# A change to a kernel

A Trainium2 kernel in raw Bass. Each change is traced through the code before it is run; then its result is given, and at the end why.

## The inputs

From the reference program:

~~~python
kernel_name = 'mk_seq_preln_d2_jaxref_r8_1499e8'
~~~

The reference program's inputs, by name, type and shape:

~~~text
L0_attn_hidden_states: float32 [4, 1024, 128]
L0_attn_wq: float32 [128, 128]
L0_attn_bq: float32 [128]
L0_attn_wk: float32 [128, 128]
L0_attn_bk: float32 [128]
L0_attn_wv: float32 [128, 128]
L0_attn_bv: float32 [128]
L0_attn_wo: float32 [128, 128]
L0_attn_bo: float32 [128]
L0_attn_wfq: float32 [128, 128]
L0_attn_bfq: float32 [128]
L0_attn_wfg: float32 [128, 128]
L0_attn_bfg: float32 [128]
L0_attn_up: float32 [16, 1, 8]
L0_attn_uz: float32 [16, 1, 8]
L0_ffn_gate_w: float32 [64, 128]
L0_ffn_gate_b: float32 [64]
L0_ffn_w1: float32 [64, 88, 128]
L0_ffn_w2: float32 [64, 128, 88]
L0_ffn_w3: float32 [64, 88, 128]
L0_ffn_ws1: float32 [176, 128]
L0_ffn_ws2: float32 [128, 176]
L0_ffn_ws3: float32 [176, 128]
L1_attn_ln1_g: float32 [128]
L1_attn_ln1_b: float32 [128]
L1_attn_wq: float32 [128, 128]
L1_attn_wk: float32 [128, 128]
L1_attn_wv: float32 [128, 128]
L1_attn_wo: float32 [128, 128]
L1_attn_bo: float32 [128]
L1_attn_ln2_g: float32 [128]
L1_attn_ln2_b: float32 [128]
L1_attn_w_ff1: float32 [128, 512]
L1_attn_b_ff1: float32 [512]
L1_attn_w_ff2: float32 [512, 128]
L1_attn_b_ff2: float32 [128]
L1_attn_w_d: float32 [128, 128]
L1_attn_b_d: float32 [128]
L1_ffn_router_w: float32 [8, 128]
L1_ffn_gate_w: float32 [8, 128, 256]
L1_ffn_gate_b: float32 [8, 256]
L1_ffn_up_w: float32 [8, 128, 256]
L1_ffn_up_b: float32 [8, 256]
L1_ffn_down_w: float32 [8, 256, 128]
L1_ffn_down_b: float32 [8, 128]
~~~

## The kernel

This version passes the check below. Parts that the changes do not touch are left out, as marked.

~~~python
from contextlib import ExitStack, contextmanager
import concourse.bass as bass
from concourse import mybir
F32 = mybir.dt.float32
F32R = mybir.dt.float32r
BF16 = mybir.dt.bfloat16
I32 = mybir.dt.int32
U32 = mybir.dt.uint32
ALU = mybir.AluOpType
ACT = mybir.ActivationFunctionType
X_AXIS = mybir.AxisListType.X
P = 128
D = 128
B, S = 4, 1024
NT = B * S // P
TB = S // P
H0, DH0 = 16, 8
GH = 4
NG = H0 // GH
R = 32
EPS = 1e-5
START = 1
E1, F1 = 8, 256
LS = 2
TPS = (2 * B * S // LS - E1) // P + E1
SLOT = D + 2
# ... lines 27 to 33 left out
    def __init__(self, eng, sem, base=0, alone=False):
        self.eng, self.sem, self.base, self.alone, self.n = eng, sem, base, alone, 0
    def done(self, ins):
        ins.then_inc(self.sem, 1)
        self.n += 1
    def settle(self):
        self.eng.wait_ge(self.sem, self.base + self.n)
        if self.alone:
            stand_alone(self.eng)
    def do(self, ins):
        self.done(ins)
        self.settle()
def project_batches(nc, t, sem, ps):
    ctx = ExitStack()
    with ctx:
        def sb(name, shape, dt=F32):
            return ctx.enter_context(nc.sbuf_tensor(name, shape, dt))
# ... lines 51 to 55 left out
        stats = sb("stats", [P, NT, 6])
        mv = sb("mv", [P, NT, 2])
        rstd = sb("rstd", [P, NT])
# ... lines 59 to 62 left out
        cT = sb("cT", [P, S])
# ... lines 64 to 69 left out
        X, qkv, gco, tp = t["X"], t["qkv"], t["gco"], t["tp"]
# ... lines 71 to 73 left out
        st_own, init, fin, rst, trd, turned, xts = (sem("p1_" + n) for n in (
            "stat_steps", "dve_first_steps", "coefficients", "rstd_ready", "xn_ready", "xn_turned", "xn_copied"))
# ... lines 76 to 79 left out
        block = ctx.enter_context(nc.Block())
        STAT_STEPS, FIN_STEPS = TB + 2, 6
# ... lines 82 to 181 left out
            def turned_rows(b):
                for c in range(2):
                    a.wait_ge(turned, 2 * b + c + 1)
                    a.activation(xT[:, b % 2, c * 512:(c + 1) * 512], tp[:, c * 512:(c + 1) * 512],
                                 ACT.Copy).then_inc(xts, 1)
# ... lines 187 to 207 left out
            def turn(b):
                for i in range(TB):
                    if i % (TB // 2) == 0:
                        e.wait_ge(trd, 2 * b + i // (TB // 2) + 1)
                    last = e.transpose(tp[:, i * P:(i + 1) * P], xn[:, b % 2, i, :], t["ident_sb"][:])
                    if i % (TB // 2) == TB // 2 - 1:
                        last.then_inc(turned, 1)
# ... lines 215 to 257 left out
    tmp = scaled[:].rearrange("p t (h d) -> p t h d", h=GH)
# ... lines 259 to 290 left out
    def __init__(self, events, after=None, b=None):
        self.events, self.after = sorted(events, key=lambda x: x[0]), after
# ... lines 293 to 315 left out
def attend(nc, t, sem, ps):
    ctx = ExitStack()
    with ctx:
        def sb(name, shape, dt=F32):
            return ctx.enter_context(nc.sbuf_tensor(name, shape, dt))
        STEPS = 16
# ... lines 322 to 330 left out
        mx, rowmax = sb("mx", [P, GH, TB, 2]), sb("rowmax", [P, GH, TB])
# ... lines 332 to 335 left out
        att = t["att"]
        qrow, krow, vaug, zeros = (t[n] for n in ("qrow", "krow", "vaug", "zeros"))
        pool_own = t["rows_steps"]
# ... lines 339 to 344 left out
        block = ctx.enter_context(nc.Block())
# ... lines 346 to 361 left out
        ALL, EARLY, LATE = range(STEPS), range(LEAD), range(LEAD, STEPS)
        FIRST = [(-40 + 0.1 * i, "QQKK"[i], 0, i % 2) for i in range(4)] + maxima(0, ALL)\
# ... lines 364 to 391 left out
        for r in (first_ring, batch0, ring_of(1, False, False)):
            assert all(x[1] == "X" for x in r.events[-Ring.BANKS:])
        def batches(eng, body):
            body(0, True, False)
            with eng.Fori(1, B - 1) as b:
                body(b, False, False)
            body(B - 1, False, True)
        @block.sync
# ... lines 400 to 405 stand in the diff
            assert PADS * PAD_ROWS * P == SLOT_ROWS and PADS == 2 * B * NG and SLOT_ROWS >= LS * SET_ROWS
            pads = t["pads"][:].rearrange("p n d -> p (n d)")
            def pad(n):
                sp.dma_start(slots[:, bass.ds(n * (PAD_ROWS * SLOT), PAD_ROWS * SLOT)], pads)\
                    .then_inc(zeroed, 16)
            W = zeros.shape[1]
# ... lines 412 to 442 left out
        def _(e):
            def event(b, ring, n):
# ... lines 445 to 447 left out
                bank = tp[ring.bank(n)]
# ... lines 449 to 477 left out
                else:
                    e.wait_ge(pool_own, (b * NG + u + 1) * POOL_STEPS)
                    src = {"Q": qrow, "K": krow}[kind]
# ... lines 481 to 485 left out
            def score_step(b, n, first):
                g, hf, kt, pair = n // 32, n // 16 % 2, n // 2 % 8, n % 2
# ... lines 488 to 537 left out
        def _(a):
            def operands(b, ring, n):
# ... lines 540 to 542 left out
                if kind == "M":
                    if ring.after is not None and (ring is not batch0 or u >= 2):
                        a.wait_ge(m_in, (b * NG + u - 1) * 16 * GH)
                    a.activation(mT[u % 2][:], bank[0:GH * 2 * TB, 0:P], ACT.Copy).then_inc(m_copied, 1)
                else:
                    dst = {"Q": qT, "K": kT}[kind][u % NG]
                    a.activation(dst[:, c * 512:(c + 1) * 512], bank[:], ACT.Copy).then_inc(qk_copied, 1)
            def context(b, u):
                a.wait_ge(pv_done, b * BS + 8 * (u + 1))
                a.activation(ctxT[u % 2][:], ctxp[:], ACT.Copy).then_inc(half_copied, 1)
            def body(b, first, last):
# ... lines 554 to 573 left out
        def _(dve):
# ... lines 575 to 583 left out
            def event(b, ring, n):
                _, kind, u, at = ring.events[n]
                bank = tp[ring.bank(n)]
                if kind == "C":
                    dve.wait_ge(tp_full, ring.full(n))
                    v = bank[:].rearrange("p (i h r) -> p i h r", i=4, h=GH)
                    dve.reciprocal(rden[:, u % 2], v[:, :, :, DH0]).then_inc(dve_c, 1)
                    dve.wait_ge(dve_c, b * 2 * NG + u + 1)
                    g, hf = u // 2 % NG, u % 2
                    tiles = bass.ds(b * TB + (4 * hf if u >= 0 else -4), 4)
                    o = att[:, tiles, g * R:(g + 1) * R].rearrange("p i (h d) -> p i h d", h=GH)
                    dve.tensor_tensor(o, v[:, :, :, 0:DH0],
                                      rden[:, u % 2].unsqueeze(3).broadcast_to([P, 4, GH, DH0]),
                                      ALU.mult).then_inc(tp_free, 1)
                elif kind == "X":
                    dve.wait_ge(tp_full, ring.full(n))
                    h, i, c = at
                    dve.reduce_max(mx[:, h, i, c:c + 1], bank[:], X_AXIS).then_inc(tp_free, 1)
                    if at == LAST_ROWS:
                        row_maxima(b, u, ring, n)
            def body(b, first, last):
                ring = ring_of(b, first, last)
                for n in range(len(ring.events)):
                    event(b, ring, n)
# ... lines 608 to 610 left out
CH = 4
NC = NT // CH
E0, K0, CAP, I0 = 64, 6, 64, 88
SI = 2 * I0
ROW = 2 * D
N_TOK = B * S
def chunks(eng, body):
    body(0, 0, True, False)
    with eng.Fori(0, NC // 2 - 1) as c2:
        for i in range(2):
            body(2 * c2 + 1 + i, (1 + i) % 2, False, False)
    body(NC - 1, 1, False, True)
def normalise_chunk(dve, out, src, mv, c):
    for k in range(CH):
        tile = c * CH + k
        last = dve.tensor_scalar(out[:, k, :], src[:, tile, :], mv[:, 0, bass.ds(tile, 1)],
                                 mv[:, 1, bass.ds(tile, 1)], ALU.subtract, ALU.mult)
    return last
def finish_stats(dve, s, stats, mv, tmp, n):
    s.done(dve.tensor_tensor(mv[:, 0, :], stats[:, :, 1], stats[:, :, 4], ALU.add))
    s.done(dve.tensor_tensor(tmp[:, 0, :], stats[:, :, 1], stats[:, :, 4], ALU.subtract))
    s.do(dve.tensor_tensor(tmp[:, 1, :], stats[:, :, 2], stats[:, :, 5], ALU.add))
    s.done(dve.tensor_scalar(mv[:, 0, :], mv[:, 0, :], 0.5, None, ALU.mult))
    s.done(dve.tensor_scalar(tmp[:, 1, :], tmp[:, 1, :], 1.0 / D, EPS, ALU.mult, ALU.add))
    s.do(dve.scalar_tensor_tensor(out=tmp[:, 0, :], in0=tmp[:, 0, :], scalar=0.25, in1=tmp[:, 0, :],
# ... lines 636 to 744 stand in the diff
        sel, rep, mask = sb("sel", [P, CH, E0]), sb("rep", [P, CH, E0]), sb("mask", [P, CH, E0])
        top = sb("top", [P, CH, 8])
        keyrow = sb("keyrow", [P, CH, E0])
# ... lines 748 to 884 stand in the diff
                for k in range(CH):
                    s.done(dve.max(top[:, k, :], sel[:, k, :]))
                s.settle()
# ... lines 888 to 942 stand in the diff
        def sb(name, shape, dt=F32):
            return ctx.enter_context(nc.sbuf_tensor(name, shape, dt))
        half = N_TOK // 2
        work = sb("work", [P, half])
        first = sb("firstk", [P, CAP])
        both = sb("bothk", [E0, 2 * CAP])
        both2 = sb("bothk2", [E0, 2 * CAP])
        found = sb("found", [E0, CAP])
        keys, slotv = t["keys"], t["slotv"]
        own, turned = sem("p5_dve_steps"), sem("p5_turned")
        block = ctx.enter_context(nc.Block())
        @block.sync
        def _(sp):
            for g in range(WB5):
                t["w5"]["load_up"](sp, g)
                t["w5"]["load_down"](sp, g)
# ... lines 959 to 965 stand in the diff
            t["w7"]["do_split"](pool)
        @block.vector
        def _(dve):
            s = Steps(dve, own)
# ... lines 970 to 979 left out
            dve.wait_ge(turned, 1)
# ... lines 981 to 988 left out
        def _(e):
            e.wait_ge(own, t["pick_steps"] - 5)
            e.transpose(ps[0][0:CAP, 0:E0], found[:], t["ident"][0:E0, 0:E0]).then_inc(turned, 1)
# ... lines 992 to 994 left out
def pick_weights(t, sb, sem):
    w = {"up": sb("w1b", [P, WB5, 2, EG5 * I0]), "down": sb("w2b", [I0, WB5, EG5 * D])}
    w["up_in"], w["down_in"] = ([sem(f"p6_{n}_weights_{i}") for i in range(WB5)] for n in ("up", "down"))
# ... lines 998 to 1006 left out
def routed_experts(nc, t, sem, ps):
    ctx = ExitStack()
    with ctx:
        def sb(name, shape, dt=F32):
            return ctx.enter_context(nc.sbuf_tensor(name, shape, dt))
        GT, EG = GT5, EG5
        NGR = E0 // EG
# ... lines 1014 to 1018 left out
        silu, hid = sb("silu5", [I0, 2, GT * P]), sb("hid5", [I0, 2, GT * P])
        sr = sb("scorerank", [P, NGR, GT, 2])
        dst, dsti = sb("dstf", [P, NGR * GT]), sb("dsti", [P, NGR * GT], I32)
        gth = [sem(f"p6_rows_in_{i}") for i in range(AHEAD)]
        sct = [sem(f"p6_rows_out_{i}") for i in range(YB)]
        turned, turned_sb, up, sil, hrd, down, own, yrd = (sem("p6_" + n) for n in (
            "turned", "turned_copied", "up_done", "silu_done", "hidden_ready", "down_done", "dve_steps",
            "y_ready"))
        block = ctx.enter_context(nc.Block())
        DVE_STEPS = EG + 4
# ... lines 1029 to 1031 left out
        def _(sp):
            for s in t["spent5"]:
                sp.sem_clear(s)
            for g in range(WB5, NGR):
                sp.wait_ge(up, g - WB5 + 1)
                t["w5"]["load_up"](sp, g)
                sp.wait_ge(down, g - WB5 + 1)
                t["w5"]["load_down"](sp, g)
        @block.gpsimd
        def _(pool):
# ... lines 1042 to 1047 left out
            def scatter(g):
                pool.wait_ge(own, (g + 1) * DVE_STEPS)
# ... lines 1050 to 1067 left out
            def turn(g):
                e.wait_ge(gth[g % AHEAD], came(g))
                if g >= 2:
                    e.wait_ge(turned_sb, g - 1)
                for k in range(GT):
                    last = e.transpose(ps[g % 2][:, k * P:(k + 1) * P], xg[:, g % AHEAD, k, 0:D], t["ident"][:])
                last.then_inc(turned, 1)
# ... lines 1075 to 1105 left out
            def turned_rows(g):
                a.wait_ge(turned, g + 1)
                a.activation(xT[:, g % 2, :], ps[g % 2][:], ACT.Copy).then_inc(turned_sb, 1)
# ... lines 1109 to 1155 left out
FF = 4 * D
KSCALE = DH1 ** -0.25
def expert_weights(nc, t, sb, sem):
    NF = F1 // P
# ... lines 1160 to 1162 left out
    w["down"] = sb("down7", [P, E1 * NF * D])
    w["loaded"], w["split_high"], w["split"] = (sem("w7_" + n) for n in ("loaded", "high_parts", "low_parts"))
# ... lines 1165 to 1185 left out
    shapes = {"wk": [P, D], "wqv": [P, 2 * D], "wo": [P, D], "bo": [P, D], "block32": [P, D], "ln": [P, 2]}
    w = {n: sb("l1_" + n, shape) for n, shape in shapes.items()}
    w["loaded"] = sem("p8_loaded")
# ... lines 1189 to 1195 left out
    ctx = ExitStack()
    with ctx:
        def sb(name, shape, dt=F32):
            return ctx.enter_context(nc.sbuf_tensor(name, shape, dt))
# ... lines 1200 to 1202 left out
        wk, wqv, wo, bo, lncol, block32, ld8 = (t["w8"][n] for n in ("wk", "wqv", "wo", "bo", "ln", "block32",
                                                                     "loaded"))
        LOADED = 16 * len(t["w8"]["transfers"])
# ... lines 1206 to 1215 left out
        stats, stats2 = sb("stats7", [P, NT, 6]), sb("stats8", [P, NT, 6])
        vrec = sb("vrec", [P, CH])
        ms, rv = sb("mean_var", [P, NT, 2]), sb("rdev", [P, 2, NT])
        X, XO, mr = t["X"], t["XO"], t["mr"]
        ld = [sem(f"p7_rows_loaded_{i}") for i in range(YB)]
        summed, xs, stat, own, rst, xo_r, h_r, biased = (sem("p7_" + n) for n in (
            "summed", "x_added", "stats", "dve_steps", "rstd_ready", "xo_normed", "h_normed", "xo_biased"))
        stat2, own2, rst2, q_own, k_own, added = (sem("p8_" + n) for n in (
            "stats", "stat_steps", "rstd_ready", "q_steps", "k_steps", "added"))
        turned, kmm, qvm, q_turned, e_turned, ctx_done, applied, projected = (sem("p8_" + n) for n in (
            "turned", "k_done", "qv_done", "q_turned", "exp_k_turned", "context_done", "applied",
            "projected"))
# ... lines 1228 to 1230 left out
        block = ctx.enter_context(nc.Block())
        Q_STEPS, K_STEPS, DEV_STEPS, MEAN_STEPS = 5, 4, CH + 3, TB + 1
        y = t["ybuf"].rearrange("(c k p s) d -> c p k (s d)", k=CH, p=P, s=K0)
        tiles = lambda c: slice(c * CH, (c + 1) * CH)
# ... lines 1235 to 1238 left out
        def _(sp):
            for c in range(NC):
                if c >= YB:
                    sp.wait_ge(summed, c - YB + 1)
                sp.dma_start(yk[:, c % YB, :, :], y[c]).then_inc(ld[c % YB], 16)
            for s in t["spent6"]:
                sp.sem_clear(s)
# ... lines 1246 to 1258 left out
                    pool.tensor_tensor(v, v, t["neg_half"][:, 0:2 * CH].rearrange("p (a k) -> p a k", a=2),
                                       ALU.pow).then_inc(rst, 1)
# ... lines 1261 to 1264 left out
                    pool.tensor_tensor(v, v, t["neg_half"][:, 0:TB], ALU.pow).then_inc(rst2, 1)
# ... lines 1266 to 1277 left out
            def turn(c):
                e.wait_ge(h_r, c + 1)
                if c >= 2:
                    e.wait_ge(q_copied, c - 1)
                for k in range(CH):
                    last = e.transpose(ps[4][:, k * P:(k + 1) * P], h[:, c % 2, k, :], t["ident"][:])
                last.then_inc(turned, 1)
# ... lines 1285 to 1313 left out
            def context(b):
                e.wait_ge(e_copied, b + 1)
                e.wait_ge(v_copied, (b + 1) * CB)
                for k in range(TB):
                    last = e.matmul(ps[5][:, 0:D], ktok[:, k, :], vtok[:, b % 2, k, :], start=(k == 0),
                                    stop=(k == TB - 1))
                last.then_inc(ctx_done, 1)
# ... lines 1321 to 1426 left out
            def normalise(c):
                dve.wait_ge(rst, c + 1)
                for k in range(CH):
                    tile = c * CH + k
                    last = dve.tensor_scalar(XO[:, tile, :], X[:, tile, :], ms[:, tile, 0:1],
                                             rv[:, 0, tile:tile + 1], ALU.subtract, ALU.mult)
                last.then_inc(xo_r, 1)
# ... lines 1434 to 1463 left out
            def context(b):
                s = Steps(dve, k_own, b * K_STEPS + 2)
                dve.wait_ge(ctx_done, b + 1)
                s.do(dve.reciprocal(krec[:], ksum[:]))
                s.done(dve.scalar_tensor_tensor(out=cmat[:], in0=ps[5][:, 0:D], scalar=krec[:],
                                                in1=block32[:], op0=ALU.mult, op1=ALU.mult))
# ... lines 1470 to 1505 left out
def feed_forward_weights(t, sb, sem):
    NF = FF // P
    shapes = {"wf1": [P, FF], "wf2": [P, NF, D], "wd": [P, D], "ln": [P, 2], "bf1": [P, NF], "bf2": [P, 1],
              "bd": [P, D]}
    w = {n: sb("ff_" + n, shape) for n, shape in shapes.items()}
    w["loaded"] = sem("p9_loaded")
# ... lines 1512 to 1518 left out
    shapes = {"rw": [P, E1], "before": [P, P], "ones": [P, P], "slot0": [P, CH * E1], "tok2": [P, NT],
              "tilenum": [P, TPS], "fills": [P, NT], "biases": [P, BROW * E1 // P]}
    w = {n: sb("moe_" + n, shape) for n, shape in shapes.items()}
    w["loaded"] = sem("p10_loaded")
# ... lines 1523 to 1528 left out
def feed_and_experts(nc, t, sem, ps):
    ctx = ExitStack()
    with ctx:
        def sb(name, shape, dt=F32):
            return ctx.enter_context(nc.sbuf_tensor(name, shape, dt))
        NF = FF // P
        W = 2 * F1
        RB, XB, YB = 4, 4, 8
# ... lines 1537 to 1540 left out
        LOADED = 16 * len(t["w9"]["transfers"])
        rw, before, ones, slot0, tok2, tilenum, fills, biases, ld10 = (t["w10"][n] for n in (
            "rw", "before", "ones", "slot0", "tok2", "tilenum", "fills", "biases", "loaded"))
        LOADED10 = 16 * len(t["w10"]["transfers"])
        w_high, w_low, w_down = (t["w7"][n] for n in ("high", "low", "down"))
        X, XO, mr = t["X"], t["XO"], t["mr"]
# ... lines 1547 to 1551 left out
        stats = sb("stats9", [P, NT, 6])
        rows = sb("slotrows", [P, RB, CH, SLOT])
        xfT = sb("xf7T", [P, CH * P])
        lg, mask, key = (sb(n, [P, NT, E1]) for n in ("lg7", "mask7", "key7"))
# ... lines 1556 to 1560 left out
        count, tiles, upto = sb("count7", [P, E1]), sb("tiles7", [P, E1]), sb("upto7", [P, E1])
# ... lines 1562 to 1568 left out
        mx, ex, den, pw = sb("mx7", [P, NT]), sb("ex7", [P, NT, E1]), sb("den7", [P, NT]), sb("pw7", [P, 2, NT])
        xg = sb("xg7", [P, XB, SLOT])
        xh, xl = sb("xh7", [P, 2, P], F32R), sb("xl7", [P, 2, P], F32R)
        sil, hid, hidT = (sb(n, [P, 2, F1]) for n in ("sil7", "hid7", "hidT7"))
        yo, dest = sb("yo7", [P, YB, D]), sb("dest7", [P, 2 * YB], I32)
        nrm, turned, hts, f1, gl, xoturned, xots, d1, xs, stat, own, rst, xb_r = (
            sem("p9_" + n) for n in (
                "normed", "turned", "turned_copied", "ff1_done", "gelu_done", "xo_turned", "xo_copied",
                "product_done", "x_added", "stats", "dve_steps", "rstd_ready", "x_biased"))
# ... lines 1578 to 1588 left out
        xturned, xhs, xls, up, sl, hd, hturned, hTs, dn, yo_r, dest_r = (sem("p11_" + n) for n in (
            "turned", "high", "low", "up_done", "silu_done", "hidden_ready", "hidden_turned", "hidden_copied",
            "down_done", "y_ready", "dest_ready"))
        yld = [sem(f"p12_pairs_in_{i}") for i in range(4)]
        first_r, both_r, st = (sem("p12_" + n) for n in ("first_added", "both_added", "stored"))
        block = ctx.enter_context(nc.Block())
# ... lines 1595 to 1653 left out
            def rstd(c):
                v = mr[:, c * CH:(c + 1) * CH, 1]
                pool.wait_ge(own, (c + 1) * MEAN_STEPS)
                pool.tensor_tensor(v, v, t["neg_half"][:, 0:CH], ALU.pow).then_inc(rst, 1)
# ... lines 1658 to 1691 left out
            def turn(c):
                e.wait_ge(nrm, c + 1)
                if c:
                    e.wait_ge(hts, c)
                for k in range(CH):
                    last = e.transpose(ps[0][:, k * P:(k + 1) * P], h[:, c % 2, k, :], t["ident"][:])
                last.then_inc(turned, 1)
# ... lines 1699 to 1894 left out
            def turned_rows(c):
                a.wait_ge(turned, c + 1)
                if c >= 2:
                    a.wait_ge(f1, (c - 1) * NF)
                a.activation(hT[:, c % 2, :], ps[0][:], ACT.Identity, bias=lncol[:, 1:2],
                             scale=lncol[:, 0:1]).then_inc(hts, 1)
# ... lines 1901 to 1905 left out
            def hidden(c):
                if c >= 2:
                    a.wait_ge(d1, c - 1)
                for n in range(NF):
                    a.wait_ge(f1, c * NF + n + 1)
                    a.activation(f[:, c % 2, n, :], ps[1 + n][:], ACT.Gelu_apprx_tanh,
                                 bias=bf1[:, n:n + 1]).then_inc(gl, 1)
# ... lines 1913 to 1964 left out
        def _(dve):
# ... lines 1966 to 2105 left out
            def hidden(n):
                dve.wait_ge(sl, n + 1)
                if n >= 2:
                    dve.wait_ge(hturned, n - 1)
                dve.tensor_tensor(hid[:, n % 2, :], sil[:, n % 2, :], ps[2 + n % 2][:, F1:2 * F1], ALU.mult)\
                    .then_inc(hd, 1)
# ... lines 2112 to 2116 left out
            def add_pairs(c):
                dve.wait_ge(wown, 16)
                dve.wait_ge(yld[c % 4], 16 * (c // 4 + 1))
                for a, done in ((0, first_r), (1, both_r)):
                    for k in range(CH):
# ... lines 2122 to 2124 left out
                        dve.scalar_tensor_tensor(out=X[:, tile, :], in0=yk[:, c % 4, k, a * D:(a + 1) * D],
                                                 scalar=pw[:, a, tile:tile + 1], in1=X[:, tile, :],
                                                 op0=ALU.mult, op1=ALU.add).then_inc(done, 1)
# ... lines 2128 to 2177 left out
def network(nc, t):
    with ExitStack() as ctx:
        def sb(name, shape, dt=F32, c=ctx):
            return c.enter_context(nc.sbuf_tensor(name, shape, dt))
        def sem(name):
            return ctx.enter_context(nc.semaphore(name))
        @contextmanager
        def passing():
            with ExitStack() as c:
                made = []
                def new(name):
                    made.append(c.enter_context(nc.semaphore(name)))
                    return made[-1]
                yield new, made
        psum = ctx.enter_context(nc.psum_tensor("psum", [P, 4096], F32))
        ps = [psum[:, i * 512:(i + 1) * 512] for i in range(8)]
# ... lines 2194 to 2197 left out
        ident = sb("ident", [P, P])
        t["X"] = sb("X", [P, NT, D])
        t["mv"], t["mr"] = sb("mv_all", [P, 2, NT]), sb("mean_rstd", [P, NT, 2])
        t["neg_half"] = sb("neg_half", [P, NT])
        t["rows_steps"] = sem("rows_built")
        t["stat_sem"], t["keys_in"] = sem("p3_stats"), sem("p4_keys_in")
# ... lines 2204 to 2209 stand in the diff
            with ExitStack() as c2:
                t["gco"] = sb("gco", [P, NT, 2, H0], F32, c2)
                attention_buffers(t, lambda n, shape, dt=F32: sb(n, shape, dt, c2), sem)
                with passing() as (own_sem, t["spent1"]):
                    project_batches(nc, t, own_sem, ps)
# ... lines 2215 to 2221 stand in the diff
            linear_weights, feed_forward_weights, router_weights))
        with ExitStack() as c:
            t["w7"]["raw"] = sb("gateup7", [P, E1, 2, F1], F32, c)
# ... lines 2225 to 2236 stand in the diff
            combine_and_attend(nc, t, own_sem, ps)
        feed_and_experts(nc, t, sem, ps)
def constants(np):
    u = np.arange(S, dtype=np.float64) - S // 2
    u2_low = np.mod(u * u, 128)
# ... lines 2242 to 2244 left out
    return {
# ... lines 2246 to 2251 left out
        "slot0": np.broadcast_to(np.tile(N_TOK // LS * np.arange(E1) + 1, CH), (P, CH * E1)).astype(np.float32),
# ... lines 2253 to 2257 left out
def kernel(**inputs):
# ... lines 2259 to 2291 left out
    t["rows"] = nc.dram_tensor("token_rows", (N_TOK, ROW), F32, kind="Internal").ap()
# ... lines 2293 to 2298 left out
~~~

## The check

Each version is built for the chip and then run in the instruction-level simulator with its race detector on. The run must end, and the outputs must be finite and agree with the reference within bounds. A version can fail by a data race, a semaphore race, a deadlock, NaN or inf, wrong values, a read of memory that it has not written, or a refusal by the build. The simulator fills memory that was never written with NaN and refuses most reads of bytes that still belong to an earlier tile.

## Change 1, to the kernel above

~~~diff
--- before.py
+++ after.py
@@ -400,6 +400,7 @@
         def _(sp):
             for s in t["spent1"]:
                 sp.sem_clear(s)
+            load_weights(sp, t["w4"])
             rows = t["ybuf"].rearrange("(p n) d -> p (n d)", p=P)
             slots = t["slots"].rearrange("(p n) d -> p (n d)", p=P)
             PADS = SLOT_ROWS // P // PAD_ROWS
@@ -636,109 +637,31 @@
                                   op0=ALU.mult, op1=ALU.mult))
     s.do(dve.tensor_tensor(mv[:, 1, :], tmp[:, 0, :], tmp[:, 1, :], ALU.add))
 STATS_STEPS = 7
-def output_projection(nc, t, sem, ps):
+def load_weights(sp, w):
+    for dst, src in w["transfers"]:
+        sp.dma_start(dst, src).then_inc(w["loaded"], 16)
+def gate_weights(t, sb, sem):
+    shapes = {"gw": [P, E0], "gb": [P, E0], "ws1": [P, SI], "ws3": [P, SI], "ws2": [I0, 2, D], "tokv": [P, NT],
+              "wo": [P, D], "bo": [P, D]}
+    w = {n: sb(n + "4", shape) for n, shape in shapes.items()}
+    w["loaded"] = sem("p4_loaded")
+    w["transfers"] = [(w["wo"][:], t["wo"]), (w["bo"][:], t["bo"].partition_broadcast(P)),
+                      (w["gw"][:], t["gate_wT"]), (w["ws1"][:], t["ws1T"]), (w["ws3"][:], t["ws3T"]),
+                      (w["ws2"][:], t["ws2T"]), (w["tokv"][:], t["tokv"]),
+                      (w["gb"][:], t["gate_b0"].partition_broadcast(P))]
+    return w
+def project_and_gate(nc, t, sem, ps):
     ctx = ExitStack()
     with ctx:
         def sb(name, shape, dt=F32):
             return ctx.enter_context(nc.sbuf_tensor(name, shape, dt))
-        wo, bo = sb("wo0", [P, D]), sb("bo0", [P, D])
-        ctile = sb("ctile", [P, 2, CH, D])
+        gw, gb, ws1, ws3, ws2, tokv, wo, bo, loaded = (t["w4"][n] for n in (
+            "gw", "gb", "ws1", "ws3", "ws2", "tokv", "wo", "bo", "loaded"))
+        LOADED = 16 * len(t["w4"]["transfers"])
+        XR = 3
         cT = sb("ctxTt", [P, 2, CH * P])
-        stats, tmp = sb("stats3", [P, NT, 6]), sb("tmp3", [P, 2, NT])
-        X, att, mv = t["X"], t["att"], t["mv"]
-        loaded, biased, taken, turned, turned_sb, proj, added, own, varr = (sem("p3_" + n) for n in (
-            "loaded", "x_biased", "ctx_taken", "turned", "turned_copied", "projected", "added",
-            "dve_steps", "var_ready"))
-        block = ctx.enter_context(nc.Block())
-        @block.sync
-        def _(sp):
-            for s in t["spent2"]:
-                sp.sem_clear(s)
-            for counter in (turned, added):
-                sp.sem_inc(counter, START)
-            sp.dma_start(wo[:], t["wo"]).then_inc(loaded, 16)
-            sp.dma_start(bo[:], t["bo"].partition_broadcast(P)).then_inc(loaded, 16)
-            load_weights(sp, t["w4"])
-        @block.gpsimd
-        def _(pool):
-            pool.wait_ge(loaded, 32)
-            with pool.Fori(0, NC) as c:
-                pool.tensor_tensor(X[:, bass.ds(c * CH, CH), :], X[:, bass.ds(c * CH, CH), :],
-                                   bo[:].unsqueeze(1).broadcast_to([P, CH, D]), ALU.add).then_inc(biased, 1)
-            pool.wait_ge(own, STATS_STEPS)
-            pool.tensor_tensor(mv[:, 1, :], mv[:, 1, :], t["neg_half"][:, 0:NT], ALU.pow).then_inc(varr, 1)
-            pool.wait_ge(varr, 1)
-        @block.scalar
-        def _(a):
-            def take(c, i):
-                a.activation(ctile[:, i, :, :], att[:, bass.ds(c * CH, CH), :], ACT.Copy).then_inc(taken, 1)
-            def body(c, i, first, last):
-                if not last:
-                    a.wait_ge(turned, START + c)
-                    take(c + 1, 1 - i)
-                a.wait_ge(turned, START + c + 1)
-                a.activation(cT[:, i, :], ps[i][:], ACT.Copy).then_inc(turned_sb, 1)
-            take(0, 0)
-            chunks(a, body)
-        @block.tensor
-        def _(e):
-            e.wait_ge(loaded, 32)
-            def turn(c, i):
-                e.wait_ge(taken, c + 1)
-                for k in range(CH):
-                    last = e.transpose(ps[i][:, k * P:(k + 1) * P], ctile[:, i, k, :], t["ident"][:])
-                last.then_inc(turned, 1)
-            def body(c, i, first, last_chunk):
-                if not last_chunk:
-                    turn(c + 1, 1 - i)
-                e.wait_ge(turned_sb, c + 1)
-                if not first:
-                    e.wait_ge(added, START + c - 1)
-                for k in range(CH):
-                    last = e.matmul(ps[2 + i][:, k * D:(k + 1) * D], cT[:, i, k * P:(k + 1) * P], wo[:],
-                                    start=True, stop=True)
-                last.then_inc(proj, 1)
-            turn(0, 0)
-            chunks(e, body)
-        @block.vector
-        def _(dve):
-            def statistics(c):
-                for k in range(CH):
-                    dve.bn_stats(stats[:, c * CH + k, :], X[:, c * CH + k, :]).then_inc(t["stat_sem"], 1)
-            def body(c, i, first, last):
-                dve.wait_ge(proj, c + 1)
-                dve.wait_ge(biased, c + 1)
-                xc = X[:, bass.ds(c * CH, CH), :]
-                dve.tensor_tensor(xc, xc, ps[2 + i][:].rearrange("p (k d) -> p k d", k=CH),
-                                  ALU.add).then_inc(added, 1)
-                if not first:
-                    dve.wait_ge(added, START + c)
-                    statistics(c - 1)
-            chunks(dve, body)
-            dve.wait_ge(added, START + NC)
-            statistics(NC - 1)
-            dve.wait_ge(t["stat_sem"], NT)
-            finish_stats(dve, Steps(dve, own), stats, mv, tmp, NT)
-def load_weights(sp, w):
-    for dst, src in w["transfers"]:
-        sp.dma_start(dst, src).then_inc(w["loaded"], 16)
-def gate_weights(t, sb, sem):
-    shapes = {"gw": [P, E0], "gb": [P, E0], "ws1": [P, SI], "ws3": [P, SI], "ws2": [I0, 2, D], "tokv": [P, NT]}
-    w = {n: sb(n, shape) for n, shape in shapes.items()}
-    w["loaded"] = sem("p4_loaded")
-    w["transfers"] = [(w["gw"][:], t["gate_wT"]), (w["ws1"][:], t["ws1T"]), (w["ws3"][:], t["ws3T"]),
-                      (w["ws2"][:], t["ws2T"]), (w["tokv"][:], t["tokv"]),
-                      (w["gb"][:], t["gate_b0"].partition_broadcast(P))]
-    return w
-def gate_and_shared(nc, t, sem, ps):
-    ctx = ExitStack()
-    with ctx:
-        def sb(name, shape, dt=F32):
-            return ctx.enter_context(nc.sbuf_tensor(name, shape, dt))
-        gw, gb, ws1, ws3, ws2, tokv, loaded = (t["w4"][n] for n in ("gw", "gb", "ws1", "ws3", "ws2", "tokv",
-                                                                    "loaded"))
-        LOADED = 16 * len(t["w4"]["transfers"])
-        xrow = sb("xrow", [P, 2, CH, ROW])
+        stats = sb("stats3", [P, NT, 6])
+        xrow = sb("xrow", [P, XR, CH, ROW])
         xnT = sb("xnT", [P, 2, CH * P])
         mx, den = sb("gmx", [P, 2, CH]), sb("gden", [P, 2, CH])
         sc = sb("gsc", [P, CH, E0])
@@ -748,137 +671,229 @@
         zero = sb("gzero", [P, E0])
         silu = sb("silu", [I0, 2 * CH * P])
         hid = sb("hid", [I0, 2, 2 * CH * P])
-        X, mv, keys = t["X"], t["mv"], t["keys"]
-        (pool_own, norm, turned, turned_sb, up, sil, hrd, down, gat, ex, own, kt, stored, ysum) = (
+        X, att, mr, keys = t["X"], t["att"], t["mr"], t["keys"]
+        (biased, ctx_turned, ctx_copied, proj, added, st_own, rst) = (sem("p4_" + n) for n in (
+            "x_biased", "ctx_turned", "ctx_copied", "projected", "proj_added", "stat_steps", "rstd_ready"))
+        (pool_own, norm, turned, turned_sb, up, sil, hrd, down, gat, ex, own, kt, keys_in, stored, ysum) = (
             sem("p4_" + n) for n in ("pool_steps", "x_normed", "turned", "turned_copied", "up_done", "silu_done",
                                      "hidden_ready", "down_done", "gate_done", "exp_done", "dve_steps",
-                                     "keys_turned", "rows_stored", "z_added"))
+                                     "keys_turned", "keys_copied", "rows_stored", "z_added"))
         block = ctx.enter_context(nc.Block())
         rows = t["rows"].rearrange("(c k p) r -> c p k r", k=CH, p=P)
-        DVE_STEPS, POOL_CHUNK = 6 + 3 * CH, 3
+        DVE_STEPS, POOL_CHUNK, STAT_STEPS = 6 + 3 * CH, 3, CH + 2
         FIRST = 1
+        def of_chunk(c):
+            return slice(c * CH, (c + 1) * CH)
+        def bc(ap):
+            return ap.unsqueeze(2).broadcast_to([P, CH, E0])
         @block.sync
         def _(sp):
-            for counter in (stored, hrd, ysum, kt, t["keys_in"]):
-                sp.sem_inc(counter, START)
-            for s in t["spent3"]:
+            for s in t["spent2"]:
                 sp.sem_clear(s)
-            with sp.Fori(0, NC // 2) as c2:
-                for i in range(2):
-                    c = 2 * c2 + i
-                    sp.wait_ge(own, FIRST + (c + 1) * DVE_STEPS)
-                    sp.dma_start(rows[c], xrow[:, i, :, :]).then_inc(stored, 16)
-            sp.wait_ge(stored, START + 16 * NC)
+            for c in range(NC):
+                sp.wait_ge(own, FIRST + (c + 1) * DVE_STEPS)
+                sp.dma_start(rows[c], xrow[:, c % XR, :, :]).then_inc(stored, 16)
+            sp.wait_ge(stored, 16 * NC)
         @block.gpsimd
         def _(pool):
             pool.wait_ge(loaded, LOADED)
-            def bc(ap):
-                return ap.unsqueeze(2).broadcast_to([P, CH, E0])
-            def body(c, i, first, last):
+            def bias(c):
+                xc = X[:, of_chunk(c), :]
+                pool.tensor_tensor(xc, xc, bo[:].unsqueeze(1).broadcast_to([P, CH, D]), ALU.add)\
+                    .then_inc(biased, 1)
+            def rstd(c):
+                pool.wait_ge(st_own, (c + 1) * STAT_STEPS)
+                v = mr[:, of_chunk(c), 1]
+                pool.tensor_tensor(v, v, t["neg_half"][:, 0:CH], ALU.pow).then_inc(rst, 1)
+            for c in range(3):
+                bias(c)
+            for c in range(2):
+                rstd(c)
+            for c in range(NC):
                 s = Steps(pool, pool_own, c * POOL_CHUNK, alone=True)
-                score = xrow[:, i, :, D:D + E0]
+                score = xrow[:, c % XR, :, D:D + E0]
                 pool.wait_ge(own, FIRST + c * DVE_STEPS + 4)
                 stand_alone(pool)
-                s.do(pool.tensor_tensor(score, score, bc(den[:, i, :]), ALU.mult))
+                s.do(pool.tensor_tensor(score, score, bc(den[:, c % 2, :]), ALU.mult))
                 s.do(pool.tensor_tensor(sel[:], score, gb[:].unsqueeze(1).broadcast_to([P, CH, E0]),
                                         ALU.add))
+                if c + 3 < NC:
+                    bias(c + 3)
                 pool.wait_ge(own, FIRST + c * DVE_STEPS + 6 + 2 * CH)
                 stand_alone(pool)
-                if not first:
-                    pool.wait_ge(kt, START + c)
+                if c:
+                    pool.wait_ge(kt, c)
                     stand_alone(pool)
-                s.do(pool.tensor_tensor(keyrow[:], mask[:], bc(tokv[:, bass.ds(c * CH, CH)]), ALU.mult))
+                s.do(pool.tensor_tensor(keyrow[:], mask[:], bc(tokv[:, of_chunk(c)]), ALU.mult))
                 assert s.n == POOL_CHUNK
-            chunks(pool, body)
+                if c + 2 < NC:
+                    rstd(c + 2)
         @block.scalar
         def _(a):
-            def exponentials(c, i):
+            def context(c):
+                a.wait_ge(ctx_turned, c + 1)
+                if c >= 2:
+                    a.wait_ge(proj, c - 1)
+                a.activation(cT[:, c % 2, :], ps[0][:], ACT.Copy).then_inc(ctx_copied, 1)
+            def turned_rows(c):
+                a.wait_ge(turned, c + 1)
+                if c >= 2:
+                    a.wait_ge(up, c - 1)
+                a.activation(xnT[:, c % 2, :], ps[0][:], ACT.Copy).then_inc(turned_sb, 1)
+            def exponentials(c):
                 a.wait_ge(own, FIRST + c * DVE_STEPS + 2)
-                a.activation(xrow[:, i, :, D:D + E0], sc[:], ACT.Exp).then_inc(ex, 1)
-            def body(c, i, first, last):
+                a.activation(xrow[:, c % XR, :, D:D + E0], sc[:], ACT.Exp).then_inc(ex, 1)
+            def key_rows(c):
+                i = c % 2
+                a.wait_ge(kt, c + 1)
+                a.activation(keys[i * E0:(i + 1) * E0, (c // 2) * CH * P:(c // 2 + 1) * CH * P], ps[7][0:E0, :],
+                             ACT.Copy).then_inc(keys_in, 1)
+            context(0)
+            context(1)
+            turned_rows(0)
+            context(2)
+            exponentials(0)
+            for c in range(NC):
                 a.wait_ge(up, c + 1)
-                a.wait_ge(hrd, START + c)
+                if c:
+                    a.wait_ge(hrd, c)
                 a.activation(silu[:], t["bank23"][0:I0, :], ACT.Silu).then_inc(sil, 1)
-                if not last:
-                    exponentials(c + 1, 1 - i)
-            exponentials(0, 0)
-            chunks(a, body)
+                if c + 1 < NC:
+                    turned_rows(c + 1)
+                if c:
+                    key_rows(c - 1)
+                if c + 3 < NC:
+                    context(c + 3)
+                if c + 1 < NC:
+                    exponentials(c + 1)
+            key_rows(NC - 1)
+            a.wait_ge(keys_in, NC)
         @block.tensor
         def _(e):
-            e.wait_ge(loaded, LOADED)
-            def turn(c, i):
+            def turn_context(c):
+                for k in range(CH):
+                    last = e.transpose(ps[0][:, k * P:(k + 1) * P], att[:, c * CH + k, :], t["ident"][:])
+                last.then_inc(ctx_turned, 1)
+            def projection(c):
+                e.wait_ge(ctx_copied, c + 1)
+                for k in range(CH):
+                    last = e.matmul(ps[6][:, k * D:(k + 1) * D], cT[:, c % 2, k * P:(k + 1) * P], wo[:],
+                                    start=True, stop=True)
+                last.then_inc(proj, 1)
+            def turn(c):
                 e.wait_ge(norm, c + 1)
                 for k in range(CH):
-                    last = e.transpose(ps[0][:, k * P:(k + 1) * P], xrow[:, i, k, 0:D], t["ident"][:])
+                    last = e.transpose(ps[0][:, k * P:(k + 1) * P], xrow[:, c % XR, k, 0:D], t["ident"][:])
                 last.then_inc(turned, 1)
-            def gate(c, i, first=False):
+            def gate(c):
                 e.wait_ge(turned_sb, c + 1)
-                if not first:
+                if c:
                     e.wait_ge(own, FIRST + (c - 1) * DVE_STEPS + 2)
                     stand_alone(e)
                 for k in range(CH):
-                    last = e.matmul(ps[1][:, k * E0:(k + 1) * E0], xnT[:, i, k * P:(k + 1) * P], gw[:],
+                    last = e.matmul(ps[1][:, k * E0:(k + 1) * E0], xnT[:, c % 2, k * P:(k + 1) * P], gw[:],
                                     start=True, stop=True)
                 last.then_inc(gat, 1)
             def turn_keys(c):
                 e.wait_ge(pool_own, (c + 1) * POOL_CHUNK)
-                e.wait_ge(t["keys_in"], START + c)
+                if c:
+                    e.wait_ge(keys_in, c)
                 stand_alone(e)
                 for k in range(CH):
                     last = e.transpose(ps[7][0:E0, k * P:(k + 1) * P], keyrow[:, k, :], t["ident"][:])
                 last.then_inc(kt, 1)
-            def down_rows(c, i):
-                e.wait_ge(hrd, START + c + 1)
-                e.wait_ge(ysum, START + c)
+            def down_rows(c):
+                e.wait_ge(hrd, c + 1)
+                if c + 3 < NC:
+                    e.wait_ge(added, c + 4)
+                elif c:
+                    e.wait_ge(ysum, c)
                 for k in range(CH):
                     for f in range(2):
                         last = e.matmul(ps[6][:, k * D:(k + 1) * D],
-                                        hid[:, i, f * CH * P + k * P:f * CH * P + (k + 1) * P],
+                                        hid[:, c % 2, f * CH * P + k * P:f * CH * P + (k + 1) * P],
                                         ws2[:, f, :], start=(f == 0), stop=(f == 1))
                 last.then_inc(down, 1)
-            def body(c, i, first, last_chunk):
+            turn_context(0)
+            e.wait_ge(loaded, LOADED)
+            projection(0)
+            turn_context(1)
+            e.wait_ge(added, 1)
+            projection(1)
+            turn(0)
+            e.wait_ge(turned_sb, 1)
+            turn_context(2)
+            gate(0)
+            for c in range(NC):
                 e.wait_ge(turned_sb, c + 1)
-                e.wait_ge(hrd, START + c)
+                if c:
+                    e.wait_ge(hrd, c)
                 for w, bank in ((ws1, 2), (ws3, 4)):
                     for f in range(2):
-                        last = e.matmul(ps[bank + f][0:I0, :], w[:, f * I0:(f + 1) * I0], xnT[:, i, :],
+                        last = e.matmul(ps[bank + f][0:I0, :], w[:, f * I0:(f + 1) * I0], xnT[:, c % 2, :],
                                         start=True, stop=True)
                 last.then_inc(up, 1)
-                if not last_chunk:
-                    turn(c + 1, 1 - i)
-                if not first:
+                if c + 2 < NC:
+                    if c < 2:
+                        e.wait_ge(added, c + 2)
+                    else:
+                        e.wait_ge(ysum, c - 1)
+                    projection(c + 2)
+                if c + 1 < NC:
+                    turn(c + 1)
+                if c:
                     turn_keys(c - 1)
-                    down_rows(c - 1, 1 - i)
-                if not last_chunk:
-                    gate(c + 1, 1 - i)
-                else:
-                    turn_keys(c)
-                    down_rows(c, i)
-            turn(0, 0)
-            gate(0, 0, first=True)
-            chunks(e, body)
+                    down_rows(c - 1)
+                if c + 3 < NC:
+                    e.wait_ge(turned_sb, c + 2)
+                    turn_context(c + 3)
+                if c + 1 < NC:
+                    gate(c + 1)
+            turn_keys(NC - 1)
+            down_rows(NC - 1)
         @block.vector
         def _(dve):
             Steps(dve, own).do(dve.memset(zero[:], 0.0))
-            def bc(ap):
-                return ap.unsqueeze(2).broadcast_to([P, CH, E0])
-            def normalise(c, i):
-                normalise_chunk(dve, xrow[:, i, :, 0:D], X, mv, c).then_inc(norm, 1)
-            def turned_rows(c, i):
-                dve.wait_ge(turned, c + 1)
-                dve.tensor_copy(xnT[:, i, :], ps[0][:]).then_inc(turned_sb, 1)
-            def logits(c, i):
+            def add_projection(c):
+                dve.wait_ge(proj, c + 1)
+                dve.wait_ge(biased, c + 1)
+                xc = X[:, of_chunk(c), :]
+                dve.tensor_tensor(xc, xc, ps[6][:].rearrange("p (k d) -> p k d", k=CH),
+                                  ALU.add).then_inc(added, 1)
+            def statistics(c):
+                s = Steps(dve, st_own, c * STAT_STEPS, alone=True)
+                dve.wait_ge(added, c + 1)
+                tiles = range(c * CH, (c + 1) * CH)
+                for i in tiles:
+                    s.done(dve.bn_stats(stats[:, i, :], X[:, i, :]))
+                s.settle()
+                for i in tiles:
+                    last = dve.bn_aggr(mr[:, i, :], stats[:, i, :])
+                s.do(last)
+                v = mr[:, of_chunk(c), 1]
+                s.done(dve.tensor_scalar(v, v, EPS, None, ALU.add))
+                assert s.n == STAT_STEPS
+            def normalise(c):
+                dve.wait_ge(rst, c + 1)
+                if c >= XR:
+                    dve.wait_ge(stored, 16 * (c - XR + 1))
+                for k in range(CH):
+                    i = c * CH + k
+                    last = dve.tensor_scalar(xrow[:, c % XR, k, 0:D], X[:, i, :], mr[:, i, 0:1], mr[:, i, 1:2],
+                                             ALU.subtract, ALU.mult)
+                last.then_inc(norm, 1)
+            def logits(c):
                 s = Steps(dve, own, FIRST + c * DVE_STEPS, alone=True)
                 dve.wait_ge(gat, c + 1)
                 g = ps[1][:, 0:CH * E0].rearrange("p (k e) -> p k e", k=CH)
-                s.do(dve.reduce_max(mx[:, i, :], g, X_AXIS))
-                s.do(dve.tensor_tensor(sc[:], g, bc(mx[:, i, :]), ALU.subtract))
-            def sums(c, i):
+                s.do(dve.reduce_max(mx[:, c % 2, :], g, X_AXIS))
+                s.do(dve.tensor_tensor(sc[:], g, bc(mx[:, c % 2, :]), ALU.subtract))
+            def sums(c):
                 s = Steps(dve, own, FIRST + c * DVE_STEPS + 2, alone=True)
                 dve.wait_ge(ex, c + 1)
-                s.do(dve.reduce_sum(den[:, i, :], xrow[:, i, :, D:D + E0], X_AXIS))
-                s.done(dve.reciprocal(den[:, i, :], den[:, i, :]))
-            def picks(c, i):
+                s.do(dve.reduce_sum(den[:, c % 2, :], xrow[:, c % XR, :, D:D + E0], X_AXIS))
+                s.done(dve.reciprocal(den[:, c % 2, :], den[:, c % 2, :]))
+            def picks(c):
                 s = Steps(dve, own, FIRST + c * DVE_STEPS + 4, alone=True)
                 dve.wait_ge(pool_own, c * POOL_CHUNK + 2)
                 stand_alone(dve)
@@ -888,55 +903,53 @@
                 s.do(dve.memset(top[:, :, K0:8], 3.0e38))
                 for k in range(CH):
                     s.done(dve.match_replace(rep[:, k, :], top[:, k, :], sel[:, k, :], -3.0e38))
-            def masks(c, first):
+            def masks(c):
                 s = Steps(dve, own, FIRST + c * DVE_STEPS + 5 + 2 * CH, alone=True)
                 s.settle()
-                if not first:
+                if c:
                     dve.wait_ge(pool_own, c * POOL_CHUNK)
                     stand_alone(dve)
                 s.done(dve.tensor_tensor(mask[:], rep[:], sel[:], ALU.not_equal))
-            def ranks(c, i):
+            def ranks(c):
                 s = Steps(dve, own, FIRST + c * DVE_STEPS + 6 + 2 * CH, alone=True)
                 s.settle()
                 for k in range(CH):
-                    s.done(dve.tensor_tensor_scan(xrow[:, i, k, D + E0:ROW], mask[:, k, :], zero[:],
+                    s.done(dve.tensor_tensor_scan(xrow[:, c % XR, k, D + E0:ROW], mask[:, k, :], zero[:],
                                                   0.0, ALU.add, ALU.add))
                 assert 6 + 2 * CH + s.n == DVE_STEPS
-            def hidden(c, i):
+            def hidden(c):
                 dve.wait_ge(sil, c + 1)
-                dve.tensor_tensor(hid[:, i, :], silu[:], t["bank45"][0:I0, :], ALU.mult).then_inc(hrd, 1)
-            def finish(c, i):
-                dve.wait_ge(kt, START + c + 1)
-                dve.tensor_copy(keys[i * E0:(i + 1) * E0, bass.ds((c - i) * (CH * P // 2), CH * P)],
-                                ps[7][0:E0, :]).then_inc(t["keys_in"], 1)
+                if c >= 2:
+                    dve.wait_ge(down, c - 1)
+                dve.tensor_tensor(hid[:, c % 2, :], silu[:], t["bank45"][0:I0, :], ALU.mult).then_inc(hrd, 1)
+            def finish(c):
                 dve.wait_ge(down, c + 1)
-                xc = X[:, bass.ds(c * CH, CH), :]
+                xc = X[:, of_chunk(c), :]
                 dve.tensor_tensor(xc, xc, ps[6][:].rearrange("p (k d) -> p k d", k=CH),
                                   ALU.add).then_inc(ysum, 1)
-            def body(c, i, first, last):
-                sums(c, i)
-                if not last:
-                    if not first:
-                        dve.wait_ge(stored, START + 16 * c)
-                    normalise(c + 1, 1 - i)
-                picks(c, i)
-                if not last:
-                    turned_rows(c + 1, 1 - i)
-                masks(c, first)
-                hidden(c, i)
-                ranks(c, i)
-                if not last:
-                    logits(c + 1, 1 - i)
-                if not first:
-                    finish(c - 1, 1 - i)
-                if last:
-                    finish(c, i)
-            normalise(0, 0)
             dve.wait_ge(loaded, LOADED)
-            turned_rows(0, 0)
-            logits(0, 0)
-            chunks(dve, body)
-            dve.wait_ge(t["keys_in"], START + NC)
+            for c in range(2):
+                add_projection(c)
+                statistics(c)
+            normalise(0)
+            logits(0)
+            for c in range(NC):
+                sums(c)
+                if c + 1 < NC:
+                    normalise(c + 1)
+                picks(c)
+                if c + 2 < NC:
+                    add_projection(c + 2)
+                masks(c)
+                hidden(c)
+                ranks(c)
+                if c + 2 < NC:
+                    statistics(c + 2)
+                if c + 1 < NC:
+                    logits(c + 1)
+                if c:
+                    finish(c - 1)
+            finish(NC - 1)
 def pick_slots(nc, t, sem, ps):
     ctx = ExitStack()
     with ctx:
@@ -959,7 +972,7 @@
             t["w7"]["load"](sp)
             for w in ("w8", "w9", "w10"):
                 load_weights(sp, t[w])
-            for s in t["spent4"]:
+            for s in t["spent3"]:
                 sp.sem_clear(s)
         @block.gpsimd
         def _(pool):
@@ -2204,6 +2217,7 @@
         t["ident_dram"], t["ident_sb"] = t["ident"], ident
         t["ident"] = ident
         t["w4"] = gate_weights(t, sb, sem)
+        t["keys"] = sb("keys", [P, N_TOK // 2])
         with ExitStack() as c:
             t["qkv"] = sb("qkv", [P, NT, 3 * D], F32, c)
             t["att"] = t["qkv"][:, :, 0:D]
@@ -2215,7 +2229,7 @@
                 with passing() as (own_sem, t["spent2"]):
                     attend(nc, t, own_sem, ps)
             with passing() as (own_sem, t["spent3"]):
-                output_projection(nc, t, own_sem, ps)
+                project_and_gate(nc, t, own_sem, ps)
         t["XO"] = sb("XO", [P, NT, D])
         t["w7"] = expert_weights(nc, t, sb, sem)
         t["w8"], t["w9"], t["w10"] = (weights(t, sb, sem) for weights in (
@@ -2225,12 +2239,8 @@
             for n, dt in (("slotv", F32), ("tok", F32), ("full", F32), ("gidx", I32)):
                 t[n] = sb(n, [P, E0 // 2], dt, c)
             t["w5"] = pick_weights(t, lambda n, shape: sb(n, shape, F32, c), sem)
-            with ExitStack() as c2:
-                t["keys"] = sb("keys", [P, N_TOK // 2], F32, c2)
-                with passing() as (own_sem, t["spent4"]):
-                    gate_and_shared(nc, t, own_sem, ps)
-                with passing() as (own_sem, t["spent5"]):
-                    pick_slots(nc, t, own_sem, ps)
+            with passing() as (own_sem, t["spent5"]):
+                pick_slots(nc, t, own_sem, ps)
             with passing() as (own_sem, t["spent6"]):
                 routed_experts(nc, t, own_sem, ps)
         with passing() as (own_sem, t["spent7"]):
~~~

### Trace

1. Diff, hunk by hunk.
- `attend` sync block: adds `load_weights(sp, t["w4"])`.
- `output_projection` is removed. `gate_weights` gains `wo`, `bo`, making 8 transfers on `p4_loaded`.
- `gate_and_shared` becomes `project_and_gate`. It has `xrow` with `XR = 3` slots, `cT`, `stats3`, `mr` instead of `mv`, and new semaphores `biased` to `rst`. `keys_in` is now its own, and START is gone.
- Sync: unrolled stores on one `stored`. Pool: `bias`, `rstd`. ACT: `context`, `turned_rows`, `key_rows`. PE: ps[0] shared by two kinds of transposes, ps[6] shared by projection and down product. DVE: `add_projection`, `statistics`, new waits.
- `pick_slots` clears `spent3`. `keys` moves to network scope. `spent4` vanishes.

2. Do the weights arrive before use? `wo4` and `bo4` are network-level tiles, and `e.wait_ge(loaded, LOADED)` stands before `projection(0)`. Pool and DVE wait on it too. LOADED is 16*8 = 128, the full sum of all increments, so no partial count is used.

3. Space: `keys` is 2048*4 = 8 KiB and `wo4`, `bo4` add 1 KiB, now live through attention and the late phases. Totals there need left-out allocations. In `project_and_gate`, qkv (48 KiB), X (16), keys (8), xrow (12), hid (8), and cT, xnT and silu (4 each) leave much of the usable space free. No total can be formed for the other phases.

4. Banks. Can `turn` or `turn_context` overwrite ps[0] before ACT copied it? PE order is context 0, projection 0 (`ctx_copied` 1), context 1, projection 1 (`ctx_copied` 2), turn 0, `turned_sb` 1, context 2. At c=0, `projection(2)` waits `ctx_copied` 3 before `turn(1)`, then `turned_sb` 2 stands before context 3. At c=5, `projection(7)` waits `ctx_copied` 8 before turn 6. At c=6 the last writer was turn 6, and `e.wait_ge(turned_sb, c + 1)` = 7 covers turn 7. ps[0] is ordered throughout.

5. ps[6]: projection 1 follows `added` 1, projection 2 follows `added` 2, projection 3 follows `added` 3. `down_rows(0)` follows `added` 4, and projection 4 follows `ysum` 1. Middle trip c=5: projection 7 follows `ysum` 4, while `down_rows(4)` in that trip waits `added` 8. `down_rows(5)` takes the other branch, `ysum` 5, and the last takes `ysum` 7. Each wait names the immediately previous reader.

6. cT and xnT: `context(c)` waits `proj` c-1, so projection c-2 is done. `turned_rows(c)` waits `up` c-1. The gate matmuls of c-2 precede that up group on PE, and matmuls complete in program order per the Trainium skill's TensorE page. Closed by that order.

7. Banks 1 to 5 and 7: gate(c) waits `own` for the earlier `logits`. The up matmuls wait `hrd` c, which follows both the Silu read and the multiply. `turn_keys(c)` waits `keys_in` c. The `keys` column offset (c//2)*512 equals the old (c-i)*256, and eight chunks fill both 64-partition halves. `hid[c%2]` is guarded by `down` c-1.

8. X and statistics. Pool `bias(c)` precedes `add_projection(c)` through `biased` c+1. `statistics(c)` waits `added` c+1. STAT_STEPS = 6: four `bn_stats`, one counted `bn_aggr`, one add of EPS. Pool waits `st_own` 6(c+1), and DVE waits `rst` c+1. The operands of Pool are SBUF only.

9. Is there a cycle? ACT `context(2)` needs context transposes issued after `turned_sb` 1, which ACT gives first. DVE trip 0 needs `ex` 1, `pool_own` 2, `proj` 3 and `sil` 1. PE issues up 0 and projection 2 early enough, and Pool passes at own 5. In trip 1, `down_rows(0)` needs `added` 4 from `add_projection(3)`, before which DVE needs only `proj` 4, already issued by PE. `finish(0)` in trip 1 gives `ysum` 1 for PE trip 2. In trip 7, `key_rows(6)` needs kt 7 and PE gives it. No cycle appears.

10. Store reuse. Before: `dve.wait_ge(stored, START + 16 * c)` ahead of `normalise(c + 1)` with two slots. At that point store c could not have been issued, since its `own` count needs `ranks(c)`. So the value 16c demanded every increment that existed.

11. After: `if c >= XR: dve.wait_ge(stored, 16 * (c - XR + 1))`. Take c=3, run in DVE trip 2 after `sums(2)`. The wait is for 16. Sync issues store 0 at own 1+18 = 19 and store 1 at own 1+36 = 37, with no wait on `stored` between. DVE reached 37 with `ranks(1)` in trip 1. So two DMAs may be in flight, giving up to 32 increments, against a wait of 16.

12. Does anything else order store 1 after store 0 completes? `sp.wait_ge(own, ...)` counts DVE steps only, and no DVE step before `normalise(3)` waits on `stored`. PE, ACT and Pool never do. Sharing the sync queue does not help: the Trainium skill's DMA page says completion is not FIFO per issuing engine, and that a wait for 16(k+1) can pass on the next DMA's engine completions when two share a semaphore, advising one semaphore per in-flight slot. The wait for 16 can thus be met by, say, 9 increments of store 0 and 7 of store 1.

13. The same at c=7, the last: wait 80 with stores 0 to 5 issued, up to 96. Stores 4 and 5 can mix. Middle c=5: wait 48, stores up to 3 issued, 64. The consequence is `normalise(3)` writing `xrow[:, 0]` while store 0 may still read it, a data race resting on the ambiguous wait. The kernel's slot rings `ld`, `sct` and `yld` use one semaphore per slot, which this one does not.

14. Clears: `spent3` now holds all 22 semaphores of the merged phase, cleared in `pick_slots` after the block ended. `sp.wait_ge(stored, 16 * NC)` ends the stores. Any use of `t["keys_in"]` in left-out lines of `pick_slots` cannot be seen.

15. Weighing: arithmetic, banks and progress all hold. The fault found is the shared `stored` waited at an intermediate total with two stores possibly outstanding. It is an ambiguity in the program's ordering, so a race detector should report the semaphore wait first. The dependent overwrite of `xrow` ranks behind it. Remaining doubt is whether the detector treats same-queue stores as ordered, and unseen space. The forecast is a semaphore race at `normalise(3)`.

Verdict before the run: it fails with a semaphore race (chance of passing: 27 in 100).

### Result

The version failed with a semaphore race.

~~~text
SemaphoreRace: DVE (I-12065) waits for semaphore $162 p4_rows_stored >= 16, which can be met by SP (I-11256) (incremented it to 16) and also by SP (I-11258) (incremented it to 32): on hardware the wait may pass after either.
~~~

## Trying a fix

Steps 11 to 13 already found this fault: SP's stores 0 and 1 share `p4_rows_stored`, whose totals are the message's 16 and 32, while DVE waits for 16 before `normalise(3)`. The repair needs one semaphore per `xrow` slot, keeping `XR = 3` and the overlap. The final wait must follow.

~~~diff
--- before.py
+++ after.py
@@ -675,8 +675,9 @@
         (biased, ctx_turned, ctx_copied, proj, added, st_own, rst) = (sem("p4_" + n) for n in (
             "x_biased", "ctx_turned", "ctx_copied", "projected", "proj_added", "stat_steps", "rstd_ready"))
-        (pool_own, norm, turned, turned_sb, up, sil, hrd, down, gat, ex, own, kt, keys_in, stored, ysum) = (
+        (pool_own, norm, turned, turned_sb, up, sil, hrd, down, gat, ex, own, kt, keys_in, ysum) = (
             sem("p4_" + n) for n in ("pool_steps", "x_normed", "turned", "turned_copied", "up_done", "silu_done",
                                      "hidden_ready", "down_done", "gate_done", "exp_done", "dve_steps",
-                                     "keys_turned", "keys_copied", "rows_stored", "z_added"))
+                                     "keys_turned", "keys_copied", "z_added"))
+        stored = [sem(f"p4_rows_stored_{i}") for i in range(XR)]
         block = ctx.enter_context(nc.Block())
         rows = t["rows"].rearrange("(c k p) r -> c p k r", k=CH, p=P)
@@ -693,6 +694,7 @@
             for c in range(NC):
                 sp.wait_ge(own, FIRST + (c + 1) * DVE_STEPS)
-                sp.dma_start(rows[c], xrow[:, c % XR, :, :]).then_inc(stored, 16)
-            sp.wait_ge(stored, 16 * NC)
+                sp.dma_start(rows[c], xrow[:, c % XR, :, :]).then_inc(stored[c % XR], 16)
+            for i in range(XR):
+                sp.wait_ge(stored[i], 16 * len(range(i, NC, XR)))
         @block.gpsimd
         def _(pool):
@@ -877,5 +879,5 @@
                 dve.wait_ge(rst, c + 1)
                 if c >= XR:
-                    dve.wait_ge(stored, 16 * (c - XR + 1))
+                    dve.wait_ge(stored[c % XR], 16 * (c // XR))
                 for k in range(CH):
                     i = c * CH + k
~~~

Before `normalise(c)`, slot `c % XR` has had `c // XR` stores, and its next store needs `own` steps that follow this wait. Each wait therefore asks for every increment that can exist. The final totals are 48, 48 and 32, or 128 for eight stores. The phase has 24 semaphores instead of 22, all cleared through `spent3`. The main risk is a second fault hidden behind this one, in left-out lines or in space; a pass is more likely. Chance of passing: 77 in 100.

The patched version passed the check.

The run confirms that per-slot counts remove the reported race and that the longer `stored` list builds; it was not run on a chip. The patch cures the fault and keeps the three slots and two stores outstanding, at the cost of two more semaphores. Each reuse wait names only its own slot's earlier stores, so no order is added beyond need. The final waits were not tested apart from the rest. The try says that the repair needs one semaphore per slot, which is too strict. By the code, two semaphores that the stores take in turn would also do: store `c - 1`, the next on the semaphore of store `c - 3`, is issued only after the wait in `normalise(c)`. That form was not run.

## Why change 1 failed

A wait for at least a count of DMA increments is safe from an increment it did not count only where that increment is ordered after the wait or after the increments it counted. The second store was ordered after neither. The Trainium skill's DMA page gives the ground: engines finish independently. Before the change the wait asked for the full total issued. A chip could be harmed: `normalise(3)` could overwrite rows still being read.

The trace in hindsight. Steps 10 to 12 decided it, and step 13's totals, 80 against 96 and 48 against 64, recount correctly.

Step 9 is false in "DVE needs only `proj` 4". Before `add_projection(3)` adds, trip 1 of DVE also waits for `ex` 2, `rst` 3, `pool_own` 5 and `biased` 4. The patched version keeps those waits and ran to its end, so no cycle follows.

The result settles step 15's doubt whether stores from one queue count as ordered: the second store's increments do not count as ordered after the first's. Steps 3 and 14 rested partly on left-out lines, and the passing run settles both for the simulator.

To carry over. When a ring of DMA buffers gains a slot, recount how many transfers may be outstanding at each reuse wait. A shared semaphore is safe where every increment that the wait does not count is ordered after the wait or after the increments it counts. Otherwise, separate semaphores for the transfers that may be outstanding together are one cure, which one per slot gives here.
